# A change to a kernel

A Trainium2 kernel in Tile. Each change is traced through the code before it is run; then its result is given, and at the end why.

## The inputs

The reference program's inputs, by name, type and shape:

~~~text
x: float32 [128, 128, 128, 1]
L0_tok_w1: float32 [8, 8, 1, 64]
L0_tok_g1: float32 [64]
L0_tok_b1: float32 [64]
L0_tok_m1: float32 [64]
L0_tok_v1: float32 [64]
L0_tok_w2: float32 [4, 4, 64, 256]
L0_tok_g2: float32 [256]
L0_tok_b2: float32 [256]
L0_tok_m2: float32 [256]
L0_tok_v2: float32 [256]
L0_attn_Wq: float32 [256, 256]
L0_attn_Wk: float32 [256, 256]
L0_attn_Wv: float32 [256, 256]
L0_attn_w_mlp: float32 [32]
L0_attn_b_mlp: float32 [1]
L0_ffn_norm_w: float32 [256]
L0_ffn_router_w: float32 [4, 256]
L0_ffn_router_b: float32 [4]
L0_ffn_qkv_w: float32 [4, 192, 64]
L0_ffn_proj_w: float32 [4, 64, 64]
L0_ffn_proj_b: float32 [4, 64]
L0_ffn_out_w: float32 [256, 256]
L1_attn_Wq: float32 [256, 256]
L1_attn_bq: float32 [256]
L1_attn_Wk: float32 [256, 256]
L1_attn_bk: float32 [256]
L1_attn_Wv: float32 [256, 256]
L1_attn_bv: float32 [256]
L1_ffn_gate_w: float32 [256, 8]
L1_ffn_gate_b: float32 [8]
L1_ffn_w1: float32 [8, 256, 1024]
L1_ffn_b1: float32 [8, 1024]
L1_ffn_w2: float32 [8, 1024, 256]
L1_ffn_b2: float32 [8, 256]
~~~

## The kernel

This version passes the check below. Parts that the changes do not touch are left out, as marked.

~~~python
from contextlib import ExitStack
import numpy as np
import concourse.bass as bass
import concourse.tile as tile
from concourse import mybir
from concourse.bass_types import dram_disjoint_views
from concourse.masks import make_identity
from concourse._compat import with_exitstack
F32 = mybir.dt.float32
I32 = mybir.dt.int32
AF = mybir.ActivationFunctionType
ALU = mybir.AluOpType
AX = mybir.AxisListType
PSUM = bass.MemoryType.PSUM
DRAM = bass.MemoryType.DRAM
P = 128
B = 128
T = 64
D = 256
# ... lines 20 to 32 stand in the diff
        nc.vector.memset(self.nhalf, -0.5)
    def buffers(self, big):
        self.x0 = big.tile([P, B * T], F32, name="x0")
        self.x1 = big.tile([P, B * T], F32, name="x1")
    def halves(self, order):
        return [x.rearrange("p (t b) -> p t b", b=B) for x in (self.x0, self.x1)]
def bcast(ap, axis, n):
    v = ap.unsqueeze(axis)
    shape = list(v.shape)
    shape[axis] = n
    return v.to_broadcast(shape)
def ln_stats(c, pool, src, n, tag):
    nc = c.nc
    mv = pool.tile([P, n, 2], F32, tag=f"mv{tag}", name=f"mv{tag}")
    rs = pool.tile([P, n], F32, tag=f"rs{tag}", name=f"rs{tag}")
    st = pool.tile([P, n, 6], F32, tag=f"st{tag}", name=f"st{tag}")
    for i in range(n):
        nc.vector.bn_stats(st[:, i, :], src[:, i, :])
    for i in range(n):
        nc.vector.bn_aggr(mv[:, i, :], st[:, i, :])
    nc.vector.tensor_scalar_add(rs, mv[:, :, 1], LN_EPS)
    nc.gpsimd.tensor_tensor(rs, rs, c.nhalf[:, :n], ALU.pow)
    return mv, rs
def ln_chunk(c, pool, src, n, dst, tag):
    mv, rs = ln_stats(c, pool, src, n, tag)
    for i in range(n):
        c.nc.vector.tensor_scalar(
            dst[:, i, :], src[:, i, :], mv[:, i, 0:1], rs[:, i : i + 1], ALU.subtract, ALU.mult
        )
def transpose_chunk(c, psum, xn, t0, n, order):
    nc = c.nc
    dst = c.halves(order)
    for fc in range(2):
        for i0 in range(0, n, 4):
            pt = psum.tile([P, 4, B], F32, tag="pt", name="pt")
            for i in range(4):
                nc.tensor.transpose(pt[:, i, :], xn[:, i0 + i, fc * P : (fc + 1) * P], c.ident)
            nc.scalar.copy(dst[fc][:, t0 + i0 : t0 + i0 + 4, :], pt)
def tokenizer(c, x, w1, bn1, w2, bn2):
    tc, nc, h2 = c.tc, c.nc, c.h2
    with (
        tc.tile_pool(name="tw", bufs=1) as wp,
        tc.tile_pool(name="tx", bufs=3) as xp,
        tc.tile_pool(name="ta", bufs=6) as ap_,
        tc.tile_pool(name="tp1", bufs=3, space=PSUM) as ps1,
        tc.tile_pool(name="tp2", bufs=4, space=PSUM) as ps2,
    ):
# ... lines 80 to 83 left out
        for k in range(2):
            nc.scalar.dma_start(w1bd[k * 64 : (k + 1) * 64, k * 64 : (k + 1) * 64], w1)
            nc.scalar.dma_start(bnv1[k * 64 : (k + 1) * 64, :], bn1)
        w2s = wp.tile([P, 8, D], F32, name="w2s")
        for k in (0, 4):
            nc.scalar.dma_start(w2s[:, k : k + 4, :], w2[k : k + 4].rearrange("k p c -> p k c"))
        for k in range(2):
            nc.scalar.dma_start(bnv2[k * 64 : (k + 1) * 64], bn2)
        def scale_offset(bnv, shape, name):
            s = wp.tile(shape, F32, name=f"s{name}")
            o = wp.tile(shape, F32, name=f"o{name}")
            nc.vector.tensor_scalar_add(s, bnv(3), BN_EPS)
            nc.gpsimd.tensor_tensor(s, s, c.nhalf[:, 0 : shape[1]], ALU.pow)
# ... lines 97 to 103 left out
        def conv1(ph):
            xt = xp.tile([P, 8, B], F32, tag="xt", name="xt")
            nc.sync.dma_start(xt, x[ph])
            a = ap_.tile([P, 8, B], F32, tag="a", name="a")
            d = ap_.tile([P, 8, B], F32, tag="d", name="d")
            for hf in range(2):
                pa = ps1.tile([P, 4, B], F32, tag="pa", name="pa")
                nc.tensor.matmul(pa, w1bd, xt[:, hf * 4 : hf * 4 + 4, :], start=True, stop=True)
                nc.scalar.activation(
                    a[:, hf * 4 : hf * 4 + 4, :], pa, AF.Identity, bias=o1, scale=s1
# ... lines 114 to 118 left out
            inner[ph], outer[ph] = a, d
        def conv2(oh):
            rows = [(kh, 2 * oh - 1 + kh) for kh in range(4) if 0 <= 2 * oh - 1 + kh < 16]
            taps = [(k * 4 + kh, src[ph]) for kh, ph in rows for k, src in ((0, inner), (1, outer))]
            for ab in range(4):
                pc = ps2.tile([P, 8, B // 2], F32, tag="pc", name="pc")
                for n, (k, src) in enumerate(taps):
                    for par in range(2):
                        r = slice(par * 64, par * 64 + 64)
                        nc.tensor.matmul(
                            pc[r],
                            w2s[:, k, ab * 64 : ab * 64 + 64],
# ... lines 131 to 134 left out
                f = ab // 2 * 128 + oh * 16 + ab % 2 * 8
                o, i = h2[:, :, f : f + 8], pc.rearrange("p w n -> p n w")
                if ab % 2:
                    nc.vector.tensor_scalar(
                        o, i, s2[:, ab : ab + 1], o2[:, ab : ab + 1], ALU.mult, ALU.add
                    )
                else:
                    nc.scalar.activation(
                        o, i, AF.Identity, bias=o2[:, ab : ab + 1], scale=s2[:, ab : ab + 1]
                    )
        for ph in range(16):
            conv1(ph)
            if ph >= 2 and ph % 2 == 0:
                conv2(ph // 2 - 1)
        conv2(7)
def relu_attention(c, wqkv, wmlp, bmlp):
    tc, nc, h2 = c.tc, c.nc, c.h2
    NB = 16
    NP = NB // 2
    with (
        tc.tile_pool(name="aw", bufs=1) as wp,
        tc.tile_pool(name="an", bufs=2) as np_,
        tc.tile_pool(name="ab", bufs=2) as bp,
        tc.tile_pool(name="aat", bufs=1) as atp,
        tc.tile_pool(name="amv", bufs=3) as mvp,
        tc.tile_pool(name="amg", bufs=5) as mgp,
        tc.tile_pool(name="ae", bufs=3) as ep,
        tc.tile_pool(name="aps", bufs=2, space=PSUM) as pss,
        tc.tile_pool(name="apc", bufs=2, space=PSUM) as psc,
        tc.tile_pool(name="apq", bufs=3, space=PSUM) as psq,
        tc.tile_pool(name="apt", bufs=1, space=PSUM) as pst,
    ):
# ... lines 167 to 185 left out
        class Block:
            def __init__(self, b0):
                self.b0, self.p0 = b0, b0 // 2
                self.pc, self.q, self.ps = {}, {}, {}
            def statistics(self, half):
                if half == 0:
                    self.st = np_.tile([P, NP, 6], F32, tag="st", name="st")
# ... lines 193 to 196 left out
            def factors(self):
                self.rs = rs = np_.tile([P, NP], F32, tag="rs", name="rs")
# ... lines 199 to 204 left out
            def normal(self, n):
                if n == 0:
                    self.xn = np_.tile([P, NP, D], F32, tag="xn", name="xn", bufs=1)
                i = slice(n, n + 1)
                nc.scalar.activation(
                    self.xn[:, n], h2[:, self.p0 + n], AF.Identity, bias=self.nb[:, i], scale=self.rs[:, i]
                )
            def transpose(self, i):
                if i == 0:
                    self.xT = bp.tile([P, 2, NP, P], F32, tag="xT", name="xT")
                self.ps["x", i] = pt = psq.tile([P, 2, 2, P], F32, tag="pq", name="pt")
                for fc in range(2):
                    for n in range(2):
                        nc.tensor.transpose(
                            pt[:, fc, n], self.xn[:, 2 * i + n, fc * P : fc * P + P], c.ident
                        )
# ... lines 221 to 280 left out
            def outcome(self, hf):
                self.ps["o", hf] = po = [psq.tile([P, NP, T], F32, tag="pq", name="po") for _ in range(2)]
                for n in range(NP):
                    for g in range(4):
                        for par in range(2):
                            r = slice(par * 64, par * 64 + 64)
                            f = (hf * 4 + g) * 32
                            nc.tensor.matmul(
                                po[par][g * 32 : g * 32 + 32, n],
                                self.v[r, n, f : f + 32],
                                self.at[r, n % 2 * 32 + n // 2 * 8 + hf * 4 + g, :],
                                start=True,
                                stop=True,
                            )
# ... lines 295 to 298 left out
            def back(self, hf, i):
                self.ps["h", hf, i] = pt = psq.tile([P, 4, P], F32, tag="pq", name="pto")
# ... lines 301 to 304 left out
            def added(self, hf, i):
                p0 = self.p0 + 4 * i
                hv = h2[:, p0 : p0 + 4].rearrange("p n (d g) -> p n g d", g=8)[:, :, hf * 4 : hf * 4 + 4]
                pt = self.ps.pop(("h", hf, i))
                nc.vector.tensor_add(hv, hv, pt.rearrange("p n (g d) -> p n g d", d=32))
        class Chunk:
            def __init__(self, blk, q0):
                self.blk, self.q0, self.parts, self.m = blk, q0, {}, {}
                self.pc = blk.pc.pop(q0)
                self.pq = self.pc[:, : 2 * NB * 8].rearrange("p (c i t) -> p c i t", c=2, i=NB)
                self.q = blk.q.pop(q0)
# ... lines 316 to 332 left out
            def add(self, i0, hf, last=False):
# ... lines 334 to 351 left out
            def transpose(self):
                self.pt = pt = pst.tile([P, 8, 64], F32, tag="pt", name="pt")
                rows = c.ident.rearrange("p (a b r) -> p b a r", b=2, r=32)
                for j in range(8):
                    for par in range(2):
                        nc.tensor.matmul(
                            pt[par * 64 : par * 64 + 64, j], self.e[:, j], rows[:, par], start=True, stop=True
                        )
            def transposed(self):
                blk, q0 = self.blk, self.q0
                if q0 == 0:
                    blk.at = atp.tile([P, 64, T], F32, tag="at", name="at")
                nc.scalar.copy(blk.at[:, :, q0 : q0 + 8], self.pt.rearrange("p q c -> p c q"))
        blocks = [Block(b0) for b0 in range(0, B, NB)]
# ... lines 366 to 489 left out
def expert_attention(c, hd, normw, wr, br, wqkv, wvT, wproj, bproj, wout):
    tc, nc, h2 = c.tc, c.nc, c.h2
    SCALE = float(1.0 / np.sqrt(np.float32(32)))
    NP = B // 2
    NB = 4
    with (
        tc.tile_pool(name="fw", bufs=1) as wp,
        tc.tile_pool(name="fb", bufs=3) as bp,
        tc.tile_pool(name="fn", bufs=2) as np_,
        tc.tile_pool(name="fv", bufs=3) as vp,
        tc.tile_pool(name="fe", bufs=4) as ep,
        tc.tile_pool(name="fps", bufs=2, space=PSUM) as pss,
        tc.tile_pool(name="fpq", bufs=4, space=PSUM) as psq,
    ):
# ... lines 504 to 522 left out
        one = wp.tile([P, NB], F32, name="one")
# ... lines 524 to 538 left out
        pb = psq.tile([4, D], F32, tag="pq", name="pb")
        for fc in range(2):
# ... lines 541 to 550 left out
        class Block:
            def __init__(self, p0):
                self.p0, self.gT = p0, gTs[p0 // NB % 3]
            def statistics(self, n0):
                if n0 == 0:
                    self.mv = np_.tile([P, NB, 2], F32, tag="mv", name="mv")
                    self.st = np_.tile([P, NB, 6], F32, tag="st", name="st")
# ... lines 558 to 560 left out
            def factors(self):
                self.rs = rs = np_.tile([P, NB], F32, tag="rs", name="rs")
# ... lines 563 to 575 left out
            def normal(self, n):
                if n == 0:
                    self.xn = np_.tile([P, NB, D], F32, tag="xn", name="xn")
                hn, i, g = h2[:, self.p0 + n, :], slice(n, n + 1), nc.gpsimd
                g.tensor_scalar(
                    self.xn[:, n, :], hn, self.mv[:, n, 0:1], self.ra[:, i], ALU.subtract, ALU.mult
                )
                g.tensor_scalar(hn, hn, self.rs[:, i], self.mr[:, i], ALU.mult, ALU.subtract)
            def transpose(self, fc):
                self.pt = psq.tile([P, NB, P], F32, tag="pq", name="ptx")
                for n in range(NB):
                    nc.tensor.transpose(self.pt[:, n], self.xn[:, n, fc * P : fc * P + P], c.ident)
# ... lines 588 to 616 left out
        class Pair:
            def __init__(self, p, blk):
                self.p, self.n, self.blk = p, p % NB, blk
                self.xT = blk.xT[:, :, p % NB, :]
                self.e, self.sm, self.pT = {}, {}, {}
                self.qk = vp.tile([P, 4, 2, 2, P], F32, tag="qk", name="qk", bufs=2)
                self.v = vp.tile([P, 4, 2, D], F32, tag="v", name="v")
# ... lines 624 to 672 left out
            def exponents(self, x):
                nc.scalar.activation(self.e[x], self.e[x], AF.Exp, scale=SCALE)
            def sums(self, x):
                nc.vector.tensor_reduce(self.sm[x], self.e[x], AX.X, ALU.add)
                nc.vector.reciprocal(self.sm[x], self.sm[x])
            def weights(self, x):
                e, sm = self.e[x], self.sm[x]
                s2 = sm.rearrange("p (m e) -> p m e", e=2)
                nc.gpsimd.tensor_mul(s2, s2, bcast(self.blk.gate[:, self.n, x::2], 1, 8))
                nc.gpsimd.tensor_mul(e, e, bcast(sm, 2, T))
            def transposed(self, x):
                e = self.e.pop(x)
                self.pT[x] = pT = ep.tile([P, 2, 4, P], F32, tag="pT", name="pT")
                for h in range(2):
                    pt = psq.tile([P, 4, P], F32, tag="pq", name="pt")
                    for cq in range(4):
                        i = h * 8 + cq * 2
                        nc.tensor.transpose(
                            pt[:, cq, :], e[:, i : i + 2, :].rearrange("p e s -> p (e s)"), c.ident
                        )
                    nc.scalar.copy(pT[:, h], pt)
            def mixed(self):
                pz = psq.tile([P, 2, P], F32, tag="pq", name="pz")
                for fc in range(2):
                    for j in range(2):
                        t = slice(j * 64, j * 64 + 64)
# ... lines 699 to 709 left out
            def output(self):
                p = self.p
                po = psq.tile([P, D], F32, tag="pq", name="po")
                for fc in range(2):
                    nc.tensor.matmul(po, self.z[:, fc], wo[:, fc, :], start=(fc == 0), stop=False)
                nc.tensor.matmul(po, self.blk.gT, bn[:, self.n, :], start=False, stop=True)
                nc.vector.tensor_add(h2[:, p], h2[:, p], po)
                if p % 4 == 3:
                    nc.sync.dma_start(
                        hd[2 * p - 6 : 2 * p + 2].rearrange("(n b) t f -> (b t) n f", b=2),
                        h2[:, p - 3 : p + 1],
                    )
        blocks = [Block(p0) for p0 in range(0, NP, NB)]
        work = {}
        def at(n, place, f, *a):
            key = (n, place) if n >= 0 else "first"
            work.setdefault(key, []).append(lambda: f(*a))
        for b, x in enumerate(blocks):
# ... lines 728 to 731 left out
            for k in range(NB):
                at(n - 8 + k, "POOL", x.normal, k)
# ... lines 734 to 744 left out
        def do(key):
            for step in work.pop(key, ()):
                step()
        do("first")
        with tc.manual_schedule():
            old, cur = None, Pair(0, blocks[0])
            for fc in range(2):
                cur.queries_keys(fc)
                cur.values(fc)
            for p in range(NP):
                new = Pair(p + 1, blocks[(p + 1) // NB]) if p + 1 < NP else None
# ... lines 756 to 758 left out
                cur.scores()
                cur.less_max(0)
                cur.less_max(1)
# ... lines 762 to 765 left out
                cur.exponents(0)
                if new:
                    new.queries_keys(1)
                cur.exponents(1)
                cur.sums(0)
                cur.weights(0)
                do((p, "DVE"))
                do((p, "ACT2"))
                cur.sums(1)
                cur.weights(1)
                do((p, "DVE2"))
                do((p, "POOL"))
                if old:
                    old.mixed()
                if new:
                    new.values(0)
                    new.values(1)
                if old:
                    old.output()
                do((p, "PE"))
                old, cur = cur, new
            for x in range(2):
                old.transposed(x)
            old.mixed()
            do((NP, "ACT"))
            old.output()
        assert not work
def linear_attention(c, hd, wqkv, bqkv):
    tc, nc, h = c.tc, c.nc, c.h
    with (
        tc.tile_pool(name="ln", bufs=2) as np_,
# ... lines 797 to 805 stand in the diff
        tc.tile_pool(name="lw", bufs=1) as wp,
        tc.tile_pool(name="ls", bufs=1) as sp,
        tc.tile_pool(name="lpq", bufs=2, space=PSUM) as psq,
        tc.tile_pool(name="lpv", bufs=2, space=PSUM) as psv,
        tc.tile_pool(name="lps", bufs=1, space=PSUM) as pss,
        tc.tile_pool(name="lpo", bufs=2, space=PSUM) as pso,
    ):
        w = wp.tile([P, 2, 3 * D], F32, name="w")
        nc.sync.dma_start(w, wqkv.rearrange("(c p) n -> p c n", p=P))
        bs = wp.tile([P, 3 * D], F32, name="bs")
        nc.scalar.dma_start(bs, bqkv.partition_broadcast(P))
        ones = wp.tile([P, P], F32, name="ones")
        nc.gpsimd.memset(ones, 1.0)
        am = wp.tile([P, P], F32, name="am")
        nc.gpsimd.memset(am, 0.0)
        for hp in range(4):
            q = wp.tile([P, 16, D], F32, tag="q", name="q")
            k = wp.tile([P, 16, D], F32, tag="k", name="k")
            v = wp.tile([P, 16, D], F32, tag="v", name="v")
            for i in range(0, 16, 2):
                pv = psv.tile([P, 2, D], F32, tag="pv", name="pv")
                for j in range(2):
                    t = hp * 16 + i + j
# ... lines 829 to 843 left out
                nc.vector.tensor_add(v[:, i : i + 2, :], pv, bcast(bs[:, 2 * D : 3 * D], 1, 2))
            q3 = q.rearrange("p t (g d) -> p (t g) d", d=32)
            st = sp.tile([P, P], F32, tag="st", name="st")
            mc = sp.tile([P, 1], F32, tag="mc", name="mc")
            dg = sp.tile([P, P], F32, tag="dg", name="dg")
            nc.vector.tensor_reduce(st, q3, AX.X, ALU.max)
            pm = pss.tile([P, P], F32, tag="pm", name="pm")
            nc.tensor.transpose(pm, st, c.ident)
            nc.vector.tensor_reduce(mc, pm, AX.X, ALU.max)
            nc.vector.tensor_scalar_mul(dg, c.ident, mc)
            pb = pss.tile([P, P], F32, tag="pm", name="pb")
            nc.tensor.matmul(pb, ones, dg, start=True, stop=True)
            nc.vector.tensor_sub(q3, q3, bcast(pb, 2, 32))
            nc.scalar.activation(q3, q3, AF.Exp)
            nc.vector.tensor_reduce(st, q3, AX.X, ALU.add)
            pr = pss.tile([P, P], F32, tag="pm", name="pr")
            nc.tensor.matmul(pr, ones, st, start=True, stop=True)
# ... lines 861 to 866 left out
            for hh in range(2):
                nc.vector.tensor_reduce(ks[:, hh], kr[:, hh], AX.X, ALU.max)
            for hh in range(2):
                nc.vector.tensor_sub(k4[:, hh], k4[:, hh], bcast(ks[:, hh], 1, T))
            nc.scalar.activation(k, k, AF.Exp)
            for hh in range(2):
                nc.vector.tensor_reduce(ks[:, hh], kr[:, hh], AX.X, ALU.add)
            nc.vector.reciprocal(ks, ks)
            for hh in range(2):
                nc.gpsimd.tensor_mul(k4[:, hh], k4[:, hh], bcast(ks[:, hh], 1, T))
            k3 = k.rearrange("p t (g d) -> p (t g) d", d=32)
            v3 = v.rearrange("p t (g d) -> p (t g) d", d=32)
            pa = pss.tile([P, P], F32, tag="pa", name="pa")
            for d in range(32):
                nc.tensor.matmul(pa, k3[:, :, d], q3[:, :, d], start=(d == 0), stop=(d == 31))
            for hh in range(2):
                r = slice(hh * 64, hh * 64 + 64)
                nc.vector.tensor_mul(am[r, r], pa[r, r], rq[r, r])
            vT = sp.tile([P, 32, B], F32, tag="vT", name="vT")
            for d0 in range(0, 32, 4):
                pt = psq.tile([P, 4, B], F32, tag="pq", name="pt")
                for d in range(4):
                    nc.tensor.transpose(pt[:, d, :], v3[:, :, d0 + d], c.ident)
                nc.scalar.copy(vT[:, d0 : d0 + 4, :], pt)
            for d0 in range(0, 32, 4):
                po = pso.tile([P, 4, 2, T], F32, tag="po", name="po")
                for d in range(4):
# ... lines 894 to 917 stand in the diff
            tc.tile_pool(name="mnp", bufs=3, space=PSUM) as npp,
            tc.tile_pool(name="mgp", bufs=1, space=PSUM) as gpp,
# ... lines 920 to 927 stand in the diff
                        for fc in range(2):
                            nc.tensor.transpose(
                                pt[:, j, fc, :], xc[:, i + j, fc * P : fc * P + P], c.ident
                            )
                    xt = np_.tile([P, 2, 2, B], F32, tag="xt", name="xt")
                    nc.scalar.copy(xt, pt)
                    for j in range(2):
                        for fc in range(2):
                            nc.tensor.matmul(
                                pl[:, t0 + i + j, :],
                                xt[:, j, fc, :],
                                wgs[:, fc, :],
                                start=(fc == 0),
                                stop=(fc == 1),
                            )
            def g8(name):
# ... lines 944 to 951 stand in the diff
            nc.scalar.activation(pb, pb, AF.Exp)
            nc.vector.tensor_reduce(m, pb, AX.X, ALU.add)
# ... lines 954 to 967 stand in the diff
                nc.vector.tensor_tensor_scan(cs[:, :, e], one, oh[:, :, e], 0.0, ALU.mult, ALU.add)
            before = gp.tile([P, P], F32, name="before")
            nc.gpsimd.memset(before, 1.0)
# ... lines 971 to 1119 stand in the diff
    o["x"] = x.transpose(2, 5, 3, 6, 4, 1, 0).reshape(16, P, 8, B)
    o["w1"] = i["L0_tok_w1"].reshape(64, 64)
    o["bn1"] = np.stack([i[f"L0_tok_{k}1"] for k in "gbmv"], axis=1)
    w2 = i["L0_tok_w2"].reshape(4, 4, 64, 8, 2, 8, 2).transpose(0, 1, 2, 4, 6, 3, 5).reshape(4, 4, 64, D)
    o["w2"] = np.concatenate([w2[:, 1:3], w2[:, 0::3]], axis=0).reshape(8, P, D)
    bn2 = np.stack([i[f"L0_tok_{k}2"] for k in "gbmv"], axis=0)
    o["bn2"] = bn2.reshape(4, 8, 2, 8, 2).transpose(1, 3, 0, 2, 4).reshape(64, 4, 4)
    q, k, v = (i[f"L0_attn_W{n}"].T for n in "qkv")
    v = v.reshape(D, 32, 8).transpose(0, 2, 1).reshape(D, D)
    o["wqkv0"] = np.concatenate([q, k, v], axis=1)
    o["wmlp"] = i["L0_attn_w_mlp"].reshape(32, 1)
    o["bmlp"] = i["L0_attn_b_mlp"]
    o["normw"] = i["L0_ffn_norm_w"].reshape(2, P).T
    o["wr"] = i["L0_ffn_router_w"].T
    o["br"] = i["L0_ffn_router_b"]
    w = i["L0_ffn_qkv_w"].reshape(4, 3, 64, 64)
    o["wqkvf"] = w[:, :2].transpose(3, 1, 0, 2).reshape(64, 512)
    o["wvf"] = w[:, 2].reshape(8, 32, 64).transpose(1, 0, 2)
    o["wproj"] = i["L0_ffn_proj_w"].reshape(4, 64, 2, 32).transpose(3, 0, 2, 1).reshape(32, 8, 64)
    o["bproj"] = i["L0_ffn_proj_b"].T
    o["wout"] = i["L0_ffn_out_w"].T
# ... lines 1141 to 1148 stand in the diff
    from concourse.bass_utils import run_bass_kernel_spmd
    nc = bacc.Bacc("TRN2", target_bir_lowering=False, num_devices=1)
    arrays = layout(**{k: np.asarray(v) for k, v in inputs.items()})
    aps = {
        k: nc.dram_tensor(f"in_{k}", v.shape, mybir.dt.from_np(v.dtype), kind="ExternalInput").ap()
        for k, v in arrays.items()
    }
    out = nc.dram_tensor("out", (B, T, D), F32, kind="ExternalOutput").ap()
    with tile.TileContext(nc) as tc:
        vit_tower(tc, aps, out)
    r = run_bass_kernel_spmd(nc, [{f"in_{k}": v for k, v in arrays.items()}], core_ids=[0])
    return r.results[0]["out"]
~~~

## The check

Each version is built for the chip and then run in the instruction-level simulator with its race detector on. The run must end, and the outputs must be finite and agree with the reference within bounds. A version can fail by a data race, a semaphore race, a deadlock, NaN or inf, wrong values, a read of memory that it has not written, or a refusal by the build. The simulator fills memory that was never written with NaN and refuses most reads of bytes that still belong to an earlier tile. Tile gives a tile its slot at its first write; tiles of one tag take their slots in the order in which the code first writes them, while other ready work may be reordered; a deadlock over slots is found when the kernel is built.

## Change 1, to the kernel above

~~~diff
--- before.py
+++ after.py
@@ -20,13 +20,17 @@
 LN_EPS = 1e-5
 BN_EPS = 1e-3
 E, CAP, F = 8, 1280, 1024
+BLK = 256
+NBLK = (B * T + E * (BLK - 1)) // BLK
+NTILE = NBLK * BLK // P
 class Ctx:
     def __init__(self, tc, const):
         nc = tc.nc
         self.tc, self.nc = tc, nc
-        self.gf = const.tile([P, T], F32, name="gf")
-        self.sidx = const.tile([P, T], I32, name="sidx")
-        self.gidx = const.tile([P, T], I32, name="gidx")
+        self.rin = const.tile([P, NTILE], I32, name="rin")
+        self.rout = const.tile([P, NTILE], I32, name="rout")
+        self.rgf = const.tile([P, NTILE], F32, name="rgf")
+        self.bexp = const.tile([P, NBLK + 1], I32, name="bexp")
         self.ident = const.tile([P, P], F32, name="ident")
         make_identity(nc, self.ident)
         self.nhalf = const.tile([P, T], F32, name="nhalf")
@@ -797,9 +801,9 @@
         tc.tile_pool(name="lnp", bufs=4, space=PSUM) as npp,
     ):
         for t0 in range(0, T, 8):
-            (nc.sync if t0 % 16 else nc.scalar).dma_start(h[:, t0 : t0 + 8, :], hd[:, t0 : t0 + 8, :])
+            (nc.sync if t0 % 16 else nc.scalar).dma_start(h[:, t0 : t0 + 8, 0:D], hd[:, t0 : t0 + 8, :])
             xn = np_.tile([P, 8, D], F32, tag="xn", name="xn")
-            ln_chunk(c, np_, h[:, t0 : t0 + 8, :], 8, xn, "a")
+            ln_chunk(c, np_, h[:, t0 : t0 + 8, 0:D], 8, xn, "a")
             transpose_chunk(c, npp, xn, t0, 8, "tb")
     xT = c.halves("tb")
     with (
@@ -894,24 +898,15 @@
                     nc.tensor.matmul(
                         po[:, d].rearrange("p h n -> p (h n)"), vT[:, d0 + d, :], am, start=True, stop=True
                     )
-                hv = h.rearrange("p n (g d) -> p d g n", d=32)[:, d0 : d0 + 4, 2 * hp : 2 * hp + 2, :]
+                hv = h[:, :, 0:D].rearrange("p n (g d) -> p d g n", d=32)[:, d0 : d0 + 4, 2 * hp : 2 * hp + 2, :]
                 nc.vector.tensor_add(hv, hv, po)
-def zero_rows(c, zp, buf):
-    nc = c.nc
-    z = zp.tile([P, 512], F32, name="z")
-    nc.gpsimd.memset(z, 0.0)
-    zr = buf[0 : E * CAP, :].rearrange("(p n r) f -> p n (r f)", p=P, r=2)
-    for n in range(0, 40, 4):
-        nc.sync.dma_start(zr[:, n : n + 4, :], bcast(z, 1, 4))
-def route(c, buf, wg, bg):
+def route(c, out, hx, wg, bg):
     tc, nc, h = c.tc, c.nc, c.h
-    gf, sidx, gidx = c.gf, c.sidx, c.gidx
     with tc.tile_pool(name="mr", bufs=1) as rp:
         bgs = rp.tile([P, E], F32, name="bgs")
         nc.sync.dma_start(bgs, bg.partition_broadcast(P))
         wgs = rp.tile([P, 2, E], F32, name="wgs")
         nc.sync.dma_start(wgs, wg.rearrange("(c p) e -> p c e", p=P))
-        xn = [x.rearrange("p (t f) -> p t f", f=D) for x in (c.x0, c.x1)]
         with (
             tc.tile_pool(name="mn", bufs=2) as np_,
             tc.tile_pool(name="mg", bufs=1) as gp,
@@ -920,8 +915,27 @@
         ):
             pl = gpp.tile([P, T, E], F32, name="pl")
             for t0 in range(0, T, 8):
-                xc = xn[t0 // 32][:, t0 % 32 : t0 % 32 + 8, :]
-                ln_chunk(c, np_, h[:, t0 : t0 + 8, :], 8, xc, "a")
+                hc = h[:, t0 : t0 + 8, :]
+                st = np_.tile([P, 8, 6], F32, tag="st", name="st")
+                for i in range(8):
+                    nc.vector.bn_stats(st[:, i, :], hc[:, i, 0:D])
+                for i in range(8):
+                    nc.vector.bn_aggr(hc[:, i, D : D + 2], st[:, i, :])
+                rs = hc[:, :, D + 1]
+                nc.vector.tensor_scalar_add(rs, rs, LN_EPS)
+                nc.gpsimd.tensor_tensor(rs, rs, c.nhalf[:, :8], ALU.pow)
+                nc.sync.dma_start(hx[:, t0 : t0 + 8, :], hc)
+                nc.scalar.dma_start(out[:, t0 : t0 + 8, :], hc[:, :, 0:D])
+                xc = np_.tile([P, 8, D], F32, tag="xc", name="xc")
+                for i in range(8):
+                    nc.vector.tensor_scalar(
+                        xc[:, i, :],
+                        hc[:, i, 0:D],
+                        hc[:, i, D : D + 1],
+                        hc[:, i, D + 1 : D + 2],
+                        ALU.subtract,
+                        ALU.mult,
+                    )
                 for i in range(0, 8, 2):
                     pt = npp.tile([P, 2, 2, B], F32, tag="pt", name="pt")
                     for j in range(2):
@@ -944,8 +958,19 @@
                 return gp.tile([P, T, E], F32, name=name)
             def g1(name):
                 return gp.tile([P, T], F32, name=name)
-            pb, oh, cs, ten = g8("pb"), g8("oh"), g8("cs"), g8("ten")
-            m, e0, pos, kept, tr = g1("m"), g1("e0"), g1("pos"), g1("kept"), g1("tr")
+            def steps(name, pattern, shape, base=0, rows=0):
+                t = gp.tile(shape, F32, name=name)
+                nc.gpsimd.iota(
+                    t, pattern, base=base, channel_multiplier=rows, allow_small_or_imprecise_dtypes=True
+                )
+                return t
+            ten = steps("ten", [[0, T], [-1, E]], [P, T, E], base=E)
+            blk = steps("blk", [[1, NBLK], [0, E]], [P, NBLK, E])
+            step = steps("step", [[BLK, CAP // BLK], [0, E]], [P, CAP // BLK, E])
+            lo = steps("lo", [[1, P]], [P, P])
+            token = steps("token", [[1, T]], [P, T], base=1, rows=T)
+            pb, oh, cs, ex = g8("pb"), g8("oh"), g8("cs"), g8("ex")
+            m, gf, pos, kept = g1("m"), g1("gf"), g1("pos"), g1("kept")
             nc.vector.tensor_add(pb, pl, bcast(bgs, 1, T))
             nc.vector.tensor_reduce(m, pb, AX.X, ALU.max)
             nc.vector.tensor_sub(pb, pb, bcast(m, 2, E))
@@ -954,14 +979,10 @@
             nc.vector.reciprocal(m, m)
             nc.vector.tensor_mul(pb, pb, bcast(m, 2, E))
             nc.vector.tensor_reduce(gf, pb, AX.X, ALU.max)
-            nc.gpsimd.iota(
-                ten, [[0, T], [-1, E]], base=E, channel_multiplier=0, allow_small_or_imprecise_dtypes=True
-            )
             nc.vector.tensor_tensor(oh, pb, bcast(gf, 2, E), ALU.is_equal)
             nc.vector.tensor_mul(oh, oh, ten)
             nc.vector.tensor_reduce(m, oh, AX.X, ALU.max)
             nc.vector.tensor_tensor(oh, ten, bcast(m, 2, E), ALU.is_equal)
-            nc.vector.tensor_scalar(e0, m, -float(CAP), float(E * CAP), ALU.mult, ALU.add)
             one = g1("one")
             nc.vector.memset(one, 1.0)
             for e in range(E):
@@ -971,149 +992,227 @@
             nc.gpsimd.affine_select(
                 before, before, [[1, P]], ALU.is_gt, 0.0, base=0, channel_multiplier=-1
             )
-            pp = gpp.tile([P, E], F32, name="pp")
-            nc.tensor.matmul(pp, before, cs[:, T - 1, :], start=True, stop=True)
-            nc.vector.tensor_add(cs, cs, bcast(pp, 1, T))
+            ones = gp.tile([P, P], F32, name="ones")
+            nc.gpsimd.memset(ones, 1.0)
+            pp = gpp.tile([P, 2, E], F32, name="pp")
+            nc.tensor.matmul(pp[:, 0], before, cs[:, T - 1, :], start=True, stop=True)
+            nc.tensor.matmul(pp[:, 1], ones, cs[:, T - 1, :], start=True, stop=True)
+            full = gp.tile([P, CAP // BLK, E], F32, name="full")
+            nblk = gp.tile([P, E], F32, name="nblk")
+            end = gp.tile([P, E], F32, name="end")
+            first = gp.tile([P, E], F32, name="first")
+            past = gp.tile([P, NBLK, E], F32, name="past")
+            be = gp.tile([P, NBLK + 1], F32, name="be")
+            nc.vector.tensor_tensor(full, bcast(pp[:, 1], 1, CAP // BLK), step, ALU.is_gt)
+            nc.vector.tensor_reduce(nblk, full.rearrange("p n e -> p e n"), AX.X, ALU.add)
+            nc.vector.tensor_tensor_scan(end, one[:, 0:E], nblk, 0.0, ALU.mult, ALU.add)
+            nc.vector.tensor_tensor(past, blk, bcast(end, 1, NBLK), ALU.is_ge)
+            nc.vector.tensor_reduce(be[:, 0:NBLK], past, AX.X, ALU.add)
+            nc.vector.tensor_scalar_min(be[:, 0:NBLK], be[:, 0:NBLK], float(E - 1))
+            nc.vector.tensor_copy(be[:, NBLK : NBLK + 1], end[:, E - 1 : E])
+            nc.vector.tensor_copy(c.bexp, be)
+            nc.vector.tensor_sub(first, end, nblk)
+            nc.vector.tensor_scalar_mul(first, first, float(BLK))
+            nc.vector.tensor_add(cs, cs, bcast(pp[:, 0], 1, T))
             nc.vector.tensor_mul(cs, cs, oh)
             nc.vector.tensor_reduce(pos, cs, AX.X, ALU.add)
+            nc.vector.tensor_scalar(kept, pos, float(CAP), None, ALU.is_le)
+            nc.vector.tensor_mul(ex, oh, bcast(first, 1, T))
+            nc.vector.tensor_reduce(m, ex, AX.X, ALU.add)
+            nc.vector.tensor_add(pos, pos, m)
+            nc.vector.tensor_mul(pos, pos, kept)
             nc.vector.tensor_scalar_add(pos, pos, -1.0)
-            nc.vector.tensor_scalar(kept, pos, float(CAP), None, ALU.is_lt)
-            nc.vector.tensor_mul(gf, gf, kept)
-            nc.gpsimd.iota(
-                tr, [[1, T]], base=E * CAP, channel_multiplier=T, allow_small_or_imprecise_dtypes=True
-            )
-            nc.vector.tensor_add(m, e0, pos)
-            nc.vector.tensor_sub(m, m, tr)
-            nc.vector.tensor_mul(m, m, kept)
-            nc.vector.tensor_add(m, m, tr)
-            nc.vector.tensor_copy(sidx, m)
-            nc.vector.tensor_scalar_min(pos, pos, float(CAP - 1))
-            nc.vector.tensor_add(pos, pos, e0)
-            nc.vector.tensor_copy(gidx, pos)
-        views = dram_disjoint_views(buf, T)
-        for t in range(T):
-            nc.gpsimd.indirect_dma_start(
-                out=views[t],
-                out_offset=bass.IndirectOffsetOnAxis(ap=sidx[:, t : t + 1], axis=0),
-                in_=xn[t // 32][:, t % 32, :],
-                in_offset=None,
-            )
-def experts(c, buf, ybuf, w1, b1, w2, b2):
+            row = gp.tile([P, 3, T], I32, name="row")
+            at = gp.tile([P, 2, T], F32, name="at")
+            nc.vector.tensor_copy(row[:, 0], pos)
+            nc.vector.tensor_single_scalar(row[:, 1], row[:, 0], 7, ALU.arith_shift_right)
+            nc.vector.tensor_single_scalar(row[:, 2], row[:, 0], P - 1, ALU.bitwise_and)
+            nc.vector.tensor_copy(at, row[:, 1:3])
+            pi = gpp.tile([P, 2, NTILE], F32, name="pi")
+            NQ = 4
+            for t0 in range(0, T, T // NQ):
+                ts = slice(t0, t0 + T // NQ)
+                lh = np_.tile([P, T // NQ, P], F32, tag="lh", name="lh")
+                hh = np_.tile([P, T // NQ, NTILE], F32, tag="hh", name="hh")
+                hv = np_.tile([P, T // NQ, 2, NTILE], F32, tag="hv", name="hv")
+                nc.vector.tensor_tensor(
+                    hh, bcast(lo[:, 0:NTILE], 1, T // NQ), bcast(at[:, 0, ts], 2, NTILE), ALU.is_equal
+                )
+                nc.vector.tensor_tensor(
+                    lh, bcast(lo, 1, T // NQ), bcast(at[:, 1, ts], 2, P), ALU.is_equal
+                )
+                nc.gpsimd.tensor_mul(hv[:, :, 0], hh, bcast(token[:, ts], 2, NTILE))
+                for i in range(T // NQ):
+                    nc.scalar.activation(
+                        hv[:, i, 1], hh[:, i], AF.Copy, scale=gf[:, t0 + i : t0 + i + 1]
+                    )
+                for i in range(T // NQ):
+                    nc.tensor.matmul(
+                        pi,
+                        lh[:, i],
+                        hv[:, i],
+                        start=(t0 + i == 0),
+                        stop=(t0 + i == T - 1),
+                    )
+            id1 = gp.tile([P, NTILE], F32, name="id1")
+            off = gp.tile([P, NTILE], F32, name="off")
+            nc.vector.tensor_copy(id1, pi[:, 0])
+            nc.vector.tensor_copy(c.rgf, pi[:, 1])
+            nc.vector.tensor_scalar(c.rin, id1, -1.0, 0.0, ALU.add, ALU.max)
+            nc.vector.tensor_scalar(off, id1, 0.0, float(2 * B * T), ALU.is_equal, ALU.mult)
+            nc.vector.tensor_add(off, off, id1)
+            nc.vector.tensor_scalar_add(c.rout, off, -1.0)
+def experts(c, out, hx, w1, w2, b2):
     tc, nc = c.tc, c.nc
-    NT = 5
+    EN = mybir.EngineType
+    hrows = hx.rearrange("b t f -> (b t) f")
+    views = dram_disjoint_views(out.rearrange("b t f -> (b t) f"), NTILE)
+    why = "an expert's number, from a sum of at most 8 and capped at 7"
     with (
-        tc.tile_pool(name="ew", bufs=2) as wp,
+        tc.tile_pool(name="ew", bufs=3) as wp,
+        tc.tile_pool(name="eg", bufs=3) as gp,
         tc.tile_pool(name="ex", bufs=2) as xp,
         tc.tile_pool(name="ept", bufs=2, space=PSUM) as pst,
-        tc.tile_pool(name="eph", bufs=2, space=PSUM) as psh,
-        tc.tile_pool(name="epo", bufs=2, space=PSUM) as pso,
+        tc.tile_pool(name="eph", bufs=3, space=PSUM) as psh,
+        tc.tile_pool(name="epo", bufs=3, space=PSUM) as pso,
+        ExitStack() as nest,
     ):
-        for e in range(E):
-            w1s = wp.tile([P, 2, F], F32, tag="w1", name="w1s")
-            nc.sync.dma_start(w1s, w1[e].rearrange("(c p) f -> p c f", p=P))
-            w2s = wp.tile([P, 8, D], F32, tag="w2", name="w2s")
-            nc.scalar.dma_start(w2s, w2[e].rearrange("(c p) f -> p c f", p=P))
-            b1s = wp.tile([P, 8], F32, tag="b1", name="b1s")
-            nc.sync.dma_start(b1s, b1[e])
-            b2s = wp.tile([P, D], F32, tag="b2", name="b2s")
-            nc.scalar.dma_start(b2s, b2[e].partition_broadcast(P))
-            for hf in range(2):
-                r0 = e * CAP + hf * NT * P
-                xr = xp.tile([P, NT, D], F32, tag="xr", name="xr")
+        class Block:
+            def __init__(self, n):
+                self.n = n
+            def load(self):
+                n = self.n
+                e = nc.values_load(
+                    c.bexp[0:1, n : n + 1],
+                    engines=[EN.SP],
+                    min_val=0,
+                    max_val=E - 1,
+                    skip_runtime_bounds_check_because=why,
+                )
+                self.w1 = wp.tile([P, 2 * F + 8], F32, tag="w1", name="w1s")
+                nc.sync.dma_start(self.w1, w1[bass.ds(e, 1)].rearrange("o p f -> p (o f)"))
+                self.w2 = wp.tile([P, 8, D], F32, tag="w2", name="w2s")
                 nc.sync.dma_start(
-                    xr, buf[r0 : r0 + NT * P, :].rearrange("(n p) f -> p n f", p=P)
+                    self.w2, w2[bass.ds(e, 1)].rearrange("o p (c f) -> p (o c) f", f=D)
                 )
-                xt = xp.tile([P, 2, NT, P], F32, tag="xt", name="xt")
-                for n in range(NT):
-                    pt = pst.tile([P, 2, P], F32, tag="pt", name="pt")
+                self.b2 = wp.tile([P, D], F32, tag="b2", name="b2s")
+                nc.sync.dma_start(
+                    self.b2, b2[bass.ds(e, 1)].rearrange("o f -> (o f)").partition_broadcast(P)
+                )
+                self.g = gp.tile([P, 2, D + 2], F32, tag="g", name="g")
+                for r in range(2):
+                    i = 2 * n + r
+                    nc.gpsimd.indirect_dma_start(
+                        out=self.g[:, r, :],
+                        out_offset=None,
+                        in_=hrows,
+                        in_offset=bass.IndirectOffsetOnAxis(ap=c.rin[:, i : i + 1], axis=0),
+                    )
+            def normal(self):
+                self.xn = xp.tile([P, 2, D], F32, tag="xn", name="xn")
+                for r in range(2):
+                    nc.vector.tensor_scalar(
+                        self.xn[:, r, :],
+                        self.g[:, r, 0:D],
+                        self.g[:, r, D : D + 1],
+                        self.g[:, r, D + 1 : D + 2],
+                        ALU.subtract,
+                        ALU.mult,
+                    )
+            def transpose(self):
+                pt = pst.tile([P, 2, 2, P], F32, tag="pt", name="pt")
+                for r in range(2):
                     for fc in range(2):
-                        nc.tensor.transpose(pt[:, fc, :], xr[:, n, fc * P : fc * P + P], c.ident)
-                    nc.vector.tensor_copy(xt[:, :, n, :], pt)
-                hT = xp.tile([P, 8, 2, NT * 64], F32, tag="hT", name="hT")
-                for f in range(8):
-                    ph = psh.tile([P, 2, 512], F32, tag="ph", name="ph")
-                    for n in range(2):
+                        nc.tensor.transpose(
+                            pt[:, fc, r, :], self.xn[:, r, fc * P : fc * P + P], c.ident
+                        )
+                self.xt = xp.tile([P, 2, BLK], F32, tag="xt", name="xt")
+                nc.vector.tensor_copy(self.xt, pt.rearrange("p c r n -> p c (r n)"))
+            def hidden(self):
+                self.hT = xp.tile([P, 8, BLK], F32, tag="hT", name="hT")
+                for f in range(0, 8, 2):
+                    ph = psh.tile([P, 2, BLK], F32, tag="ph", name="ph")
+                    for j in range(2):
                         for fc in range(2):
+                            w0 = fc * F + (f + j) * P
                             nc.tensor.matmul(
-                                ph[:, n, 0 : NT * 64],
-                                w1s[:, fc, f * P : f * P + P],
-                                xt[:, fc].rearrange("p n r -> p (n r)")[
-                                    :, n * NT * 64 : (n + 1) * NT * 64
-                                ],
-                                start=(fc == 0),
-                                stop=(fc == 1),
+                                ph[:, j], self.w1[:, w0 : w0 + P], self.xt[:, fc], start=(fc == 0), stop=(fc == 1)
                             )
-                    nc.scalar.activation(
-                        hT[:, f], ph[:, :, 0 : NT * 64], AF.Relu, bias=b1s[:, f : f + 1]
-                    )
-                yr = xp.tile([P, NT, D], F32, tag="yr", name="yr")
-                for n in range(NT):
+                    for j in range(2):
+                        nc.scalar.activation(
+                            self.hT[:, f + j],
+                            ph[:, j],
+                            AF.Relu,
+                            bias=self.w1[:, 2 * F + f + j : 2 * F + f + j + 1],
+                        )
+            def outcome(self):
+                y = xp.tile([P, 2, D], F32, tag="y", name="y")
+                for r in range(2):
                     po = pso.tile([P, D], F32, tag="po", name="po")
                     for f in range(8):
                         nc.tensor.matmul(
-                            po,
-                            hT[:, f].rearrange("p n r -> p (n r)")[:, n * P : n * P + P],
-                            w2s[:, f, :],
-                            start=(f == 0),
-                            stop=(f == 7),
+                            po, self.hT[:, f, r * P : r * P + P], self.w2[:, f, :], start=(f == 0), stop=(f == 7)
                         )
-                    nc.vector.tensor_add(yr[:, n, :], po, b2s)
-                nc.scalar.dma_start(
-                    ybuf[r0 : r0 + NT * P, :].rearrange("(n p) f -> p n f", p=P), yr
-                )
-def collect(c, ybuf, out):
-    tc, nc, h = c.tc, c.nc, c.h
-    gf, gidx = c.gf, c.gidx
-    NG = 8
-    with tc.tile_pool(name="o", bufs=3) as op:
-        for t0 in range(0, T, NG):
-            y = op.tile([P, NG, D], F32, tag="y", name="y")
-            for i in range(NG):
-                nc.gpsimd.indirect_dma_start(
-                    out=y[:, i, :],
-                    out_offset=None,
-                    in_=ybuf,
-                    in_offset=bass.IndirectOffsetOnAxis(ap=gidx[:, t0 + i : t0 + i + 1], axis=0),
-                )
-            for i in range(NG):
-                nc.scalar.activation(
-                    y[:, i, :], y[:, i, :], AF.Copy, scale=gf[:, t0 + i : t0 + i + 1]
-                )
-            nf = op.tile([P, NG, D], I32, tag="nf", name="nf")
-            a = op.tile([P, NG, D], F32, tag="a", name="a")
-            b = op.tile([P, NG, D], F32, tag="b", name="b")
-            nc.vector.tensor_scalar(nf, y, 0.0, 0.0, ALU.mult, ALU.not_equal)
-            nc.vector.tensor_scalar(a, y, 0.0, 1e4, ALU.max, ALU.min)
-            nc.vector.tensor_scalar(b, y, 0.0, -1e4, ALU.min, ALU.max)
-            nc.vector.tensor_add(a, a, b)
-            nc.vector.copy_predicated(y, nf, a)
-            nc.vector.tensor_add(y, y, h[:, t0 : t0 + NG, :])
-            nc.sync.dma_start(out[:, t0 : t0 + NG, :], y)
+                    nc.vector.tensor_add(y[:, r, :], po, self.b2)
+                for r in range(2):
+                    i = 2 * self.n + r
+                    nc.scalar.activation(y[:, r, :], y[:, r, :], AF.Copy, scale=c.rgf[:, i : i + 1])
+                nf = xp.tile([P, 2, D], I32, tag="nf", name="nf")
+                a = xp.tile([P, 2, D], F32, tag="a", name="a")
+                b = xp.tile([P, 2, D], F32, tag="b", name="b")
+                nc.vector.tensor_scalar(nf, y, 0.0, 0.0, ALU.mult, ALU.not_equal)
+                nc.vector.tensor_scalar(a, y, 0.0, 1e4, ALU.max, ALU.min)
+                nc.vector.tensor_scalar(b, y, 0.0, -1e4, ALU.min, ALU.max)
+                nc.vector.tensor_add(a, a, b)
+                nc.vector.copy_predicated(y, nf, a)
+                nc.vector.tensor_add(y, y, self.g[:, :, 0:D])
+                for r in range(2):
+                    i = 2 * self.n + r
+                    nc.gpsimd.indirect_dma_start(
+                        out=views[i],
+                        out_offset=bass.IndirectOffsetOnAxis(ap=c.rout[:, i : i + 1], axis=0),
+                        in_=y[:, r, :],
+                        in_offset=None,
+                        bounds_check=B * T - 1,
+                        oob_is_err=False,
+                    )
+        count = nc.values_load(c.bexp[0:1, NBLK : NBLK + 1])
+        blocks = [Block(n) for n in range(NBLK)]
+        blocks[0].load()
+        blocks[1].load()
+        blocks[0].normal()
+        blocks[0].transpose()
+        for n, cur in enumerate(blocks):
+            if n >= CAP // BLK:
+                nest.enter_context(tc.If(count > n))
+            if n + 2 < NBLK:
+                blocks[n + 2].load()
+            cur.hidden()
+            if n + 1 < NBLK:
+                blocks[n + 1].normal()
+                blocks[n + 1].transpose()
+            cur.outcome()
 @with_exitstack
 def vit_tower(ctx: ExitStack, tc: tile.TileContext, a, out):
     const = ctx.enter_context(tc.tile_pool(name="const", bufs=1))
     dram = ctx.enter_context(tc.tile_pool(name="dram", bufs=1, space=DRAM))
     c = Ctx(tc, const)
-    buf = dram.tile([E * CAP + B * T, D], F32, name="buf")
-    ybuf = dram.tile([E * CAP, D], F32, name="ybuf")
     hd = dram.tile([B, T, D], F32, name="hd")
+    hx = dram.tile([B, T, D + 2], F32, name="hx")
     with tc.tile_pool(name="stream", bufs=1) as sp:
         c.h2 = sp.tile([P, B // 2, D], F32, name="h2")
         tokenizer(c, a["x"], a["w1"], a["bn1"], a["w2"], a["bn2"])
         relu_attention(c, a["wqkv0"], a["wmlp"], a["bmlp"])
-        with tc.tile_pool(name="z", bufs=1) as zp:
-            zero_rows(c, zp, buf)
-            expert_attention(
-                c, hd, a["normw"], a["wr"], a["br"], a["wqkvf"], a["wvf"], a["wproj"], a["bproj"], a["wout"]
-            )
+        expert_attention(
+            c, hd, a["normw"], a["wr"], a["br"], a["wqkvf"], a["wvf"], a["wproj"], a["bproj"], a["wout"]
+        )
     with tc.tile_pool(name="h", bufs=1) as hp:
-        c.h = hp.tile([P, T, D], F32, name="h")
+        c.h = hp.tile([P, T, D + 2], F32, name="h")
         with tc.tile_pool(name="big", bufs=1) as big:
             c.buffers(big)
             linear_attention(c, hd, a["wqkv1"], a["bqkv1"])
-            route(c, buf, a["wg"], a["bg"])
-        experts(c, buf, ybuf, a["we1"], a["be1"], a["we2"], a["be2"])
-        collect(c, ybuf, out)
+        route(c, out, hx, a["wg"], a["bg"])
+    experts(c, out, hx, a["we1"], a["we2"], a["be2"])
 def layout(**i):
     o = {}
     x = i["x"].reshape(B // 2, 2, 16, 8, 8, 2, 8)
@@ -1141,8 +1240,10 @@
     o["wqkv1"] = np.concatenate([i[f"L1_attn_W{n}"].T for n in "qkv"], axis=1)
     o["bqkv1"] = np.concatenate([i[f"L1_attn_b{n}"] for n in "qkv"])
     o["wg"], o["bg"] = i["L1_ffn_gate_w"], i["L1_ffn_gate_b"]
-    o["we1"], o["we2"], o["be2"] = i["L1_ffn_w1"], i["L1_ffn_w2"], i["L1_ffn_b2"]
-    o["be1"] = i["L1_ffn_b1"].reshape(8, 8, P).transpose(0, 2, 1)
+    w = i["L1_ffn_w1"].reshape(8, 2, P, F).transpose(0, 2, 1, 3).reshape(8, P, 2 * F)
+    o["we1"] = np.concatenate([w, i["L1_ffn_b1"].reshape(8, 8, P).transpose(0, 2, 1)], axis=2)
+    o["we2"] = i["L1_ffn_w2"].reshape(8, 8, P, D).transpose(0, 2, 1, 3).reshape(8, P, 8 * D)
+    o["be2"] = i["L1_ffn_b2"]
     return {k: np.ascontiguousarray(v) for k, v in o.items()}
 def kernel(**inputs):
     import concourse.bacc as bacc
~~~

### Trace

1. The hunks, in order.
- Constants: `BLK` = 256, `NBLK` = (8192 + 2040) // 256 = 39, `NTILE` = 78. `Ctx` gains `rin`, `rout`, `rgf` [128, 78] and `bexp` [128, 40].
- `linear_attention`: `h` is 258 wide and addressed as `0:D`.
- `zero_rows` and its DMAs go; `route` takes `out`, `hx`.
- `route` loop: statistics land in `h[:, :, D:D+2]`; stores to `hx` and `out`; new tag `xc`.
- Five iota tiles; PSUM `pp` [128, 2, 8]; block tables; new `pos`; PSUM `pi` [128, 2, 78]; tags `lh`, `hh`, `hv`.
- `experts`: 39 blocks; pools `ew` 3, `eg` 3, `ex` 2; PSUM 2 + 3 + 3; nested `tc.If`; scatters into `views`. `collect` goes.
- `vit_tower`: `hx` in DRAM; `experts` runs after pool `h` closes.
- `layout`: `we1` [8, 128, 2056], `we2` [8, 128, 2048].

2. Are columns 256 and 257 of `h` read before being written? `linear_attention` slices `0:D` in the three printed uses. In `route`, `bn_aggr(hc[:, i, D : D + 2], ...)` writes both for i = 0..7 before `dma_start(hx[...], hc)`. Column 257 becomes (var + eps)^-0.5 in place, as `ln_stats` computes it. Eight trips fill all 64 rows of `hx`.

3. PSUM space. `route`: `npp` 3 banks (`pt` is 512 fp32), `pl` 512 fp32, `pp` 16, `pi` 156, each padded to a bank: 6 of 8. `experts`: `pt` 512, `ph` 512, `po` 256 fp32, one bank each, 2 + 3 + 3 = 8, which fits exactly. The `pi` matmul has 156 columns, below 512.

4. SBUF per partition. `route`: `h` 66,048 B; `xc` 16 KiB, `xt` 4 KiB, `lh` 16 KiB, `hh` 9,984 B, `hv` 19,968 B, `gp` about 18 KiB; about 150 KiB, with `big` closed. `experts`: `w1` 24,672, `w2` 24,576, `b2` 3,072, `g` 6,192, `ex` about 40 KiB. Both lie far below 208 KiB.

5. Accumulation. `pp[:, 0]` and `pp[:, 1]` are single matmuls with `start=True`; the Trainium skill, "PSUM — Partial Sum Buffer", states that such a start clears bits and leaves data, so half 0 survives. In `ph`, group j = 0 finishes fc = 0, 1 before j = 1 starts. `pi` is one group of 64 matmuls alone in its bank. Every VectorE read of `pp`, `pi`, `po` has one PSUM input; GpSimd's `tensor_mul` touches only SBUF.

6. Block tables. `pp[:, 1]` holds the total per expert. `step` = 0, 256, ..., 1024, so `nblk` = min(5, ceil(total/256)). `end` is its running sum. The sum of ceilings is at most (8192 + 8·255)/256 = 39.97, hence 39 = `NBLK`. `past` counts experts with `end <= n`, which is the expert of block n, capped at 7. Could `count` be below 5, where blocks 0..4 run unconditionally? Spare blocks are treated like empty rows in step 8, so it would be harmless.

7. Positions. `pos` is 1-based; `is_le CAP` equals the former 0-based `is_lt`. A kept token gets `first + pos - 1`: for expert 0, pos 1 gives row 0; for pos 1280, `first` + 1279 lies inside 5 blocks. A dropped token gets -1: shift gives -1, mask gives 127. `hh` matches no column for -1, so the product adds zero. The highest row is 9983 = tile 77, partition 127. The result `pi[p, 0, j]` is the sum over batch rows and t of `lh`·`hv`; kept rows are unique, so one term survives: `token` = 64·b + t + 1, at most 8192, exact in fp32. `rin` = id − 1 indexes `(b t)` of `hrows` correctly. Whether the build accepts the shift and mask on int32 tiles is not stated for this builder; the Trainium skill, "DVE: scalar operands, raw-bit mode, write accounting and state across instructions", describes both as ALU operations, and input and output share a dtype.

8. Empty rows. `id1` = 0 gives `rin` = max(−1, 0) = 0, a written row; `rgf` = 0; `rout` = 16384 − 1 = 16383, above `bounds_check` 8191 with `oob_is_err=False`, so the row is skipped. Real indices are unique across all 78 scatters. A dropped token keeps `out` = `h` from `route`, matching the former `gf * kept` = 0.

9. Weights. `we1[e, p, c·F + f]` = w1[e, 128c + p, f], read at `fc * F + (f + j) * P`; the bias at `2 * F + f + j` is b1[e, 128(f + j) + p]. `we2[e, p, c·D + d]` = w2[e, 128c + p, d], read as `w2[:, f, :]`. Block n uses tiles 2n, 2n + 1, rows 256n onwards, with `xt` columns `(r n)` and `hT[:, f, r * P : ...]` agreeing.

10. Slots. Prologue: loads 0, 1 take two of three. Trip 0: load 2 takes the third. Trip 1: load 3 needs the slot of block 0, whose last readers are in `outcome` of trip 0, earlier in the code. Trip 36 loads block 38; trips 37 and 38 load nothing. `xt`: trip n holds n and n + 1, two slots; n + 1 reuses that of n − 1, last read in trip n − 1. No reader waits on a later write.

11. Conditions. `tc.If(count > n)` opens at n = 5 and nests to n = 38, closed by `nest` first among the contexts. Tiles cross inwards only: block 5 is loaded in trip 3, normalised in trip 4, used inside If 5; block 7 is loaded in If 5 and last read in If 7, nested within it. With count = 36, trip 35 loads block 37 and transposes block 36, neither used; their `rin` columns are 0 and `bexp` is 7, both written. Can the slot taken in If 5 by load 7 be freed, given that block 4's tiles were born outside? Their last reader, trip 4, precedes the If. Load 8 in If 6 needs block 5's slot, born outside, last read inside If 5 before If 6 opens. Whether the release is placed there or only at the tile's own level, after all the nested Ifs, is builder behaviour on which the Trainium skill does not say; the printed dependencies have no cycle.

12. The output order. `route` writes `out[:, t0 : t0 + 8, :]` on the ScalarE queue; the scatters overwrite the same rows from GpSimd through `views`. The Trainium skill, "DMA: Bandwidth & Descriptors", states that only a wait on the completion semaphore orders two DMAs. The stores read `hc`, while `experts` reads `hx`, written by other DMAs. The order rests on dependency tracking between `out` and its views. The passing code had the pattern in both directions (`zero_rows` then views of `buf`, then reads), with the views taken from the tracked tensor, here `dram_disjoint_views(out.rearrange(...), NTILE)` after the stores were traced. The gathers read `hrows`, a plain view of the `hx` tile, so they follow its eight writes.

13. Weighing. The arithmetic, layouts, space and written-before-read checks close on printed lines. Two doubts remain, neither shown as a fault: slot release or register use across 34 nested Ifs (a build deadlock or refusal), and the scatter over `out` after the store in `route` (a data race). The riskiest new access is that scatter; its bounds are closed by `bounds_check=B * T - 1` with `oob_is_err=False`, its order by the views deriving from `out`. The forecast is a pass.

Verdict before the run: it passes the check (chance of passing: 62 in 100).

### Result

The version deadlocked.

~~~text
DeadlockException: Deadlock detected!
Tile w1s_26649 (needed by I-26645, BassTileConditionalBlock from kernel.py::1078) is waiting for a slot of tag 'w1' of pool 'ew' (bufs=3); all of that tag's slots are held by w1s_26368, w1s_26461, w1s_26555.
If the tiles on a line above must be live at the same time, raise bufs= for their tag or give some of them another tag.
  line 1258, in kernel: with tile.TileContext(nc) as tc:
~~~

## Trying a fix

Step 11 named this: w1s_26649 is the load in a nested If (I-26645); the number spacing suggests block 8 in If 6. w1s_26368, w1s_26461 and w1s_26555 hold all three slots. Tiles crossing inwards, also `w2`, `b2`, `g`, `xt`, need fixed buffers that require no release there.

~~~diff
--- before.py
+++ after.py
@@ -1081,4 +1081,6 @@
             def __init__(self, n):
                 self.n = n
+                self.w1, self.w2, self.b2, self.g = held[n % 3]
+                self.xt = xts[n % 2]
             def load(self):
                 n = self.n
@@ -1090,15 +1092,11 @@
                     skip_runtime_bounds_check_because=why,
                 )
-                self.w1 = wp.tile([P, 2 * F + 8], F32, tag="w1", name="w1s")
                 nc.sync.dma_start(self.w1, w1[bass.ds(e, 1)].rearrange("o p f -> p (o f)"))
-                self.w2 = wp.tile([P, 8, D], F32, tag="w2", name="w2s")
                 nc.sync.dma_start(
                     self.w2, w2[bass.ds(e, 1)].rearrange("o p (c f) -> p (o c) f", f=D)
                 )
-                self.b2 = wp.tile([P, D], F32, tag="b2", name="b2s")
                 nc.sync.dma_start(
                     self.b2, b2[bass.ds(e, 1)].rearrange("o f -> (o f)").partition_broadcast(P)
                 )
-                self.g = gp.tile([P, 2, D + 2], F32, tag="g", name="g")
                 for r in range(2):
                     i = 2 * n + r
@@ -1127,5 +1125,4 @@
                             pt[:, fc, r, :], self.xn[:, r, fc * P : fc * P + P], c.ident
                         )
-                self.xt = xp.tile([P, 2, BLK], F32, tag="xt", name="xt")
                 nc.vector.tensor_copy(self.xt, pt.rearrange("p c r n -> p c (r n)"))
             def hidden(self):
@@ -1178,4 +1175,14 @@
                     )
         count = nc.values_load(c.bexp[0:1, NBLK : NBLK + 1])
+        held = [
+            (
+                wp.tile([P, 2 * F + 8], F32, tag="w1", name="w1s"),
+                wp.tile([P, 8, D], F32, tag="w2", name="w2s"),
+                wp.tile([P, D], F32, tag="b2", name="b2s"),
+                gp.tile([P, 2, D + 2], F32, tag="g", name="g"),
+            )
+            for _ in range(3)
+        ]
+        xts = [xp.tile([P, 2, BLK], F32, tag="xt", name="xt") for _ in range(2)]
         blocks = [Block(n) for n in range(NBLK)]
         blocks[0].load()
~~~

Loads 0 to 2 and transposes 0 and 1 write every fixed buffer before If 5, so no crossing tile asks for a slot inside an If. Reuse is ordered by tracked reads and writes: load 8 follows the readers of block 5. Space is unchanged. The other tiles begin and end at one nesting level. Registers over 34 nested Ifs, slots of those other tiles and the scatters over `out` remain risks; a pass is likelier than not. Chance of passing: 70 in 100.

The patched version passed the check.

The run confirms that fixed buffers for `w1`, `w2`, `b2`, `g` and `xt` remove the deadlock, and that neither registers across the nested Ifs nor the scatters over `out` fail the check; the patched version was not run on a chip. The patch cures the fault and keeps the buffer counts, the prefetch and the Ifs. Only `w1` was named by the message; no run tested the other four buffers alone.

## Why change 1 failed

Tile schedules an If block as one unit, so a tile first written outside a block and read inside it keeps its slot until that block ends. This is the builder's behaviour, and the message and the passing run bear it out. `nest` keeps If 5 open until after trip 38, so If 6 waits for a release that waits for the block containing If 6. Before the change, `tag="w1"` had no If around it.

On a chip. The build stops while the instructions are being ordered, so no program exists and nothing reaches a chip.

The trace in hindsight. Step 11 reached the spot: "Load 8 in If 6 needs block 5's slot, born outside, last read inside If 5". It then left the release open and closed on "the printed dependencies have no cycle". Following its second alternative, a release only after all the nested Ifs, would have given the cycle: `nest.enter_context(tc.If(count > n))` closes no block before the loop ends.

Step 10 counted slots as in straight-line code. Its `xt` count holds only through trip 5: in If 6 block 7's `xt` would find both slots held by blocks 5 and 6. Step 13 knew of the doubt and still forecast a pass. Its other doubt about order, the scatter over `out`, stands unchanged in the patched version and raised no race in the simulator. The sizes in steps 3 and 6 recount correctly. Step 4 holds for `route`: it took `big` as closed, and the call to `route` now stands outside the `big` pool, whose `x0` and `x1` are 32 KiB each per partition. Without them its total stays about 150 KiB, far below 208 KiB. The build reported no lack of space, and the patched version passed.

To carry over. When a loop that prefetches into tagged pool tiles is put under nested `tc.If` blocks, count a tile written outside a block and read inside it as holding its slot until that block closes. Compare the tiles so held, plus the new one, with `bufs`.
